# A change to a kernel

A Trainium2 kernel in Tile for eight cores. Each change is traced through the code before it is run; then its result is given, and at the end why.

## The inputs

From the reference program:

~~~python
kernel_name = 'mk_macaron_d1_jaxref_r8_d9d753'
~~~

The reference program's inputs, by name, type and shape, before any split over the cores:

~~~text
L0_attn_x: bfloat16 [32, 256, 128]
L0_attn_Wq: bfloat16 [128, 128]
L0_attn_Wk: bfloat16 [128, 128]
L0_attn_Wv: bfloat16 [128, 128]
L0_attn_Wo: bfloat16 [128, 128]
L0_attn_bo: bfloat16 [128]
L0_ffn_ln1_g: bfloat16 [128]
L0_ffn_ln1_b: bfloat16 [128]
L0_ffn_Wqkv: bfloat16 [128, 384]
L0_ffn_Wproj: bfloat16 [128, 128]
L0_ffn_ln2_g: bfloat16 [128]
L0_ffn_ln2_b: bfloat16 [128]
L0_ffn_Wgate: bfloat16 [128, 8]
L0_ffn_W1: bfloat16 [8, 128, 512]
L0_ffn_b1: bfloat16 [8, 512]
L0_ffn_W2: bfloat16 [8, 512, 128]
L0_ffn_b2: bfloat16 [8, 128]
~~~

## The kernel

This version passes the check below. Parts that the changes do not touch are left out, as marked.

~~~python
import math
import ml_dtypes
import numpy as np
import concourse.bass as bass
from concourse import mybir
from concourse.kernels.custom_comms.mesh import tile_mesh_allgather_device
dt = mybir.dt
AF = mybir.ActivationFunctionType
ALU = mybir.AluOpType
AX = mybir.AxisListType
F32, F16, BF16 = dt.float32, dt.float16, dt.bfloat16
GROUP = [list(range(8))]
EPS = 1e-5
CAPACITY = 2048.0
def input_shard_spec():
    return {}
def _f32_consts():
    p = np.arange(128)
    f = (p % 64) // 8 % 4
    inv = (1.0 / 10000.0 ** (np.arange(0, 8, 2, dtype=np.float32) / np.float32(8.0))).astype(np.float32)
    ang = np.arange(256, dtype=np.float32)[None, :] * inv[f][:, None]
    cos, sin = np.cos(ang), np.sin(ang)
    sc = np.float32(1.0 / math.sqrt(8.0))
    expw = np.tile(8.0 - np.arange(8, dtype=np.float32), (128, 1))
    return np.concatenate([cos * sc, sin * sc, cos, sin, expw], axis=1).astype(np.float32)
def _bf16_consts():
    p = np.arange(128)
    ident = np.eye(128)
    tri = (p[:, None] <= p[None, :]).astype(np.float64)
    ones = np.ones((128, 128))
    return np.concatenate([ident, tri, ones], axis=1).astype(ml_dtypes.bfloat16)
BIG = 60000.0
def _f16_consts():
    sel = np.zeros((128, 4, 2, 64))
    for hp in range(2):
        sel[48 + hp, :, hp, :] = 1.0
    r = np.arange(64)
    sel[64:, :, :] = BIG * np.eye(64)[:, None, None, :]
    tq = np.zeros((128, 64))
    tk = np.zeros((128, 64))
    tq[64:] = -BIG * (r[None, :] < r[:, None])
    tk[64:] = -BIG * (r[None, :] > r[:, None])
    return np.concatenate([sel.reshape(128, 512), tq, tk], axis=1).astype(np.float16)
# ... lines 44 to 46 left out
    def __init__(self, prio, gen, t, last):
        self.prio, self.gen, self.t, self.last, self.req = prio, gen, t, last, None
class Order:
    HOP, TABLE, BIAS = 0.2, 1.3, 0.15
    def __init__(self, tokens):
        self.free = {"pe": 0.0, "act": 0.0, "dve": 0.0, "pool": 0.0, "sp": 0.0}
        self.tokens = {k: [(0.0, f"{k}{i}") for i in range(n)] for k, n in tokens.items()}
        self.procs, self.cur, self.table = [], None, None
    def spawn(self, prio, gen):
        c = self.cur
        p = Proc(prio, gen, c.t if c else 0.0, c.last if c else None)
        self.procs.append(p)
        self.step(p, None)
    def step(self, p, value):
        keep, self.cur = self.cur, p
        try:
            p.req = p.gen.send(value)
        except StopIteration:
            self.procs.remove(p)
        self.cur = keep
    def delay(self, d):
        self.cur.t += d
    def fire(self, ev):
        ev.t = self.cur.t
    def put(self, token):
        self.tokens[token.rstrip("0123456789")].append((self.cur.t, token))
    def run(self):
        while self.procs:
            moved = True
            while moved:
                moved = False
                for p in list(self.procs):
                    if isinstance(p.req, Event) and p.req.t is not None:
                        p.t = max(p.t, p.req.t)
                        p.req = None
                        self.step(p, None)
                        moved = True
            best = None
            for p in self.procs:
                if p.req is None or isinstance(p.req, Event):
                    continue
                fastest = None
                for opt in p.req if isinstance(p.req, list) else (p.req,):
                    eng, d, tok, table = (opt + (None, None))[:4]
                    start = max(p.t + (0.0 if p.last == eng else self.HOP), self.free[eng])
                    if tok:
                        if not self.tokens[tok]:
                            continue
                        start = max(start, min(self.tokens[tok])[0] + self.HOP)
                    end = start + d + (self.BIAS if eng == "dve" else 0.0)
                    if fastest is None or end < fastest[0]:
                        fastest = (end, start, eng, d, tok, table)
                if fastest and (best is None or (fastest[1], p.prio) < best[0]):
                    best = ((fastest[1], p.prio), p) + fastest[2:]
            if best is None:
                assert not self.procs, [(p.prio, p.gen.__name__) for p in self.procs]
                return
            (start, _), p, eng, d, tok, table = best
            if table and table != self.table:
                self.table = table
                d += self.TABLE
            got = eng
            if tok:
                got = min(self.tokens[tok])
                self.tokens[tok].remove(got)
                got = got[1]
            p.t = self.free[eng] = start + d
            p.last = eng
            self.step(p, got)
def kernel(tc, ins, outs):
    nc = tc.nc
    V, S, G, T = nc.vector, nc.scalar, nc.gpsimd, nc.tensor
    out = outs[0]
    PS = bass.MemoryType.PSUM
    cf_d = nc.inline_tensor(_f32_consts(), name="cf32")
    cb_d = nc.inline_tensor(_bf16_consts(), name="cbf16")
    rk_d = nc.inline_tensor(
        np.repeat((np.arange(8)[None, :] < np.arange(8)[:, None]).astype(np.float32), 8, axis=1), name="rkmask"
    )
    ch_d = nc.inline_tensor(_f16_consts(), name="cf16")
    with (
        tc.manual_schedule(engines={mybir.EngineType.PE, mybir.EngineType.Activation, mybir.EngineType.DVE, mybir.EngineType.Pool}),
        tc.tile_pool(name="const", bufs=1) as cp,
        tc.tile_pool(name="state", bufs=1) as sp,
        tc.tile_pool(name="work", bufs=1) as wp,
        tc.tile_pool(name="small", bufs=3) as mp,
        tc.tile_pool(name="psum", bufs=1, space=PS) as psp,
    ):
        cb = cp.tile([128, 128 * 3], BF16, name="cb")
        nc.scalar.dma_start(out=cb[:], in_=cb_d[:, :])
        xin = [cp.tile([128, 4, 128], BF16, name=f"xin{j}") for j in range(2)]
        pid = nc.sync.partition_id()
        def load_x(j):
            xd = ins["L0_attn_x"][bass.ds(pid * 2 + 16 * j, 2), :, :].rearrange("b (q p) d -> p (b q) d", p=128)
            nc.sync.dma_start(out=xin[j][:], in_=xd)
        load_x(0)
        rows = cp.tile([36, 128], BF16, name="rows")
        for i, k in enumerate(["L0_ffn_ln1_g", "L0_ffn_ln1_b", "L0_ffn_ln2_g", "L0_ffn_ln2_b"]):
            nc.sync.dma_start(out=rows[32 + i : 33 + i, :], in_=ins[k][:].rearrange("(o d) -> o d", o=1))
        nc.sync.dma_start(out=rows[0:32, :], in_=ins["L0_ffn_b1"][:, :].rearrange("e (c f) -> (e c) f", f=128))
        wqkv = cp.tile([128, 384], BF16, name="wqkv")
        nc.scalar.dma_start(out=wqkv[:], in_=ins["L0_ffn_Wqkv"][:, :])
        ch = cp.tile([128, 640], F16, name="ch")
        nc.scalar.dma_start(out=ch[:], in_=ch_d[:, :])
        cf = cp.tile([128, 1024 + 8], F32, name="cf")
        nc.scalar.dma_start(out=cf[:], in_=cf_d[:, :])
        load_x(1)
        wproj = cp.tile([128, 128], BF16, name="wproj")
        nc.sync.dma_start(out=wproj[:], in_=ins["L0_ffn_Wproj"][:, :])
        wg = cp.tile([128, 8], BF16, name="wg")
        nc.sync.dma_start(out=wg[:], in_=ins["L0_ffn_Wgate"][:, :])
        bo = cp.tile([1, 128], BF16, name="bo")
        wa = cp.tile([128, 4, 128], BF16, name="wa")
        b2 = cp.tile([32, 4, 128], BF16, name="b2")
        rkm = cp.tile([128, 64], F32, name="rkm")
        w1 = cp.tile([128, 8, 512], BF16, name="w1")
        w2 = cp.tile([128, 8, 4, 128], BF16, name="w2")
        def load_rest():
            for e in range(0, 8, 2):
                yield ("sp", 1.0)
                nc.sync.dma_start(
                    out=w1[:, e : e + 2, :], in_=ins["L0_ffn_W1"][e : e + 2, :, :].rearrange("e d f -> d e f")
# ... lines 169 to 174 left out
            G.memset(b2[:], 0.0)
            yield ("sp", 3.0)
            for t in range(4):
                nc.sync.dma_start(out=b2[8 * t : 8 * t + 8, t, :], in_=ins["L0_ffn_b2"][:, :])
            nc.sync.dma_start(out=rkm[:], in_=rk_d[bass.ds(pid, 1), :].to_broadcast([128, 64]))
            yield ("sp", 2.5)
            for i, k in enumerate(["L0_attn_Wq", "L0_attn_Wk", "L0_attn_Wv", "L0_attn_Wo"]):
                nc.sync.dma_start(out=wa[:, i, :], in_=ins[k][:, :])
            nc.sync.dma_start(out=bo[:], in_=ins["L0_attn_bo"][:].rearrange("(o d) -> o d", o=1))
            O.delay(2.0)
            yield ("pool", 1.5)
            for j in range(2):
# ... lines 187 to 196 left out
        qd = [cp.tile([128, 2, 8, 256], F16, name=f"qd{j}") for j in range(3)]
        kz = [cp.tile([128, 8, 4, 2, 64], F16, name=f"kz{j}") for j in range(3)]
        kd = [cp.tile([128, 2, 8, 256], F16, name=f"kd{j}") for j in range(3)]
        qz = [cp.tile([128, 8, 4, 2, 64], F16, name=f"qz{j}") for j in range(3)]
        zsel = ch[:, 0:512].rearrange("p (o c) -> p o c", o=1).to_broadcast([128, 8, 512])
        def clear_copy(d):
            G.memset(d[:, 1, :, :].rearrange("p a t -> p (a t)").bitcast(F32), 0.0)
        def set_mask(eng, d, c0):
            m = ch[:, c0 : c0 + 64].rearrange("p (o c) -> p o c", o=1).to_broadcast([128, 32, 64])
            eng(d[:, 0, :, :].rearrange("p a (b t) -> p (a b) t", t=64), m)
        def set_select(eng, d):
            eng(d[:].rearrange("p a b h t -> p (a b h t)").rearrange("p (u c) -> p u c", c=512), zsel)
        nhalf = cp.tile([128, 8], F32, name="nhalf")
        V.memset(nhalf[:], -0.5)
        euler = cp.tile([128, 32], F32, name="euler")
        V.memset(euler[:], math.e)
        for d in (kd[0], kd[1]):
            clear_copy(d)
        id16 = cp.tile([128, 128], F16, name="id16")
        V.tensor_copy(id16[:], idb)
        id32 = cp.tile([128, 128], F32, name="id32")
        V.tensor_copy(id32[:], idb)
        scr = [nc.dram_tensor(f"scr{i}", [2, 2, 3, 8, 8, 256], F16) for i in range(12)]
        mscr = [nc.dram_tensor(f"mscr{i}", [2, 8, 4, 64], F16) for i in range(12)]
        vz = [cp.tile([128, 2, 4, 8, 18], F16, name=f"vz{j}") for j in range(2)]
        prob = [cp.tile([128, 6 * 512], F16, name=f"prob{i}") for i in range(2)]
        cols = cp.tile([128, 36], F32, name="cols")
        b1c = cols[:, 0:32].rearrange("p (e c) -> p e c", e=8)
        g1c, be1c, g2c, be2c = (cols[:, 32 + i : 33 + i] for i in range(4))
        perm = lambda a: a.rearrange("p (h i c) -> p h i c", h=2, i=8)
        wqr = cp.tile([128, 4, 128], BF16, name="wqr")
        wvf = cp.tile([128, 128], BF16, name="wvf")
        wap = cp.tile([128, 2, 128], BF16, name="wap")
        wv5 = wqkv[:].rearrange("p (c h s i) -> p s h i c", h=2, s=3, i=8)
        O = Order({"m": 2, "st": 3, "mx": 2, "po": 1, "front": 2, "ln": 2, "wv": 2})
        table = lambda n: [Event() for _ in range(n)]
        ready_m, ready_s, ready_v, ready_w = table(3), table(3), Event(), Event()
        fed, sent_hi, sent, loaded, filled, max_done, maxed, score_done = (table(12) for _ in range(8))
        valued = table(12)
        def bank(tok, shape, dtype=F32):
            return psp.tile(shape, dtype, tag=tok, name=tok)
        def prepare():
            O.delay(3.5)
            yield ("dve", 0.6)
            set_mask(V.tensor_copy, kd[0], 576)
            O.delay(2.0)
            tok = yield ("pe", 0.2, "m")
            prow = bank(tok, [128, 36], BF16)
            T.transpose(prow[:], rows[:], idb[0:36, 0:36])
            yield ("dve", 0.1)
            V.tensor_copy(cols[:], prow[:])
            prow = None
            O.put(tok)
            for j in (1, 0):
                yield ("dve", 0.9)
                r = perm(wqr[:, 2 * j + 1, :])
                for hp in range(2):
                    V.tensor_copy(perm(wqr[:, 2 * j, :])[:, hp, :, :], wv5[:, j, hp, :, :])
                    V.tensor_scalar(
# ... lines 256 to 281 left out
            set_mask(V.tensor_copy, qd[0], 512)
            yield ("act", 3.5)
            set_select(S.copy, kz[0])
            O.fire(ready_s[0])
            yield ("pool", 2.4)
            clear_copy(qd[1])
            clear_copy(kd[2])
            yield ("dve", 0.6)
            set_mask(V.tensor_copy, qd[1], 512)
            yield ("act", 3.5)
            set_select(S.copy, kz[1])
            O.fire(ready_s[1])
            yield ("pool", 4.0)
            set_mask(G.tensor_copy, kd[2], 576)
            yield ("act", 3.5)
            set_select(S.copy, qz[2])
            O.fire(ready_m[2])
            yield ("pool", 6.0)
            clear_copy(qd[2])
            set_mask(G.tensor_copy, qd[2], 512)
            for t_ in prob:
                G.memset(t_[:, 2048:3072].bitcast(F32), 0.0)
            yield ("act", 3.5)
            set_select(S.copy, kz[2])
            O.fire(ready_s[2])
        x = [sp.tile([128, 4, 128], F32, name=f"x{j}") for j in range(2)]
        xn = [sp.tile([128, 4, 128], F32, name=f"xn{j}") for j in range(2)]
        h2 = [sp.tile([128, 512], F16, name=f"h2_{j}") for j in range(2)]
        h2lo = [sp.tile([128, 512], F16, name=f"h2lo_{j}") for j in range(2)]
        saved = sp.tile([128, 8, 4, 128], F16, name="saved")
        def stats(src, double, k):
            yield ("dve", 0.4)
            st = wp.tile([128, 2, 6], F32, tag="bst" + k, name="bst")
            mv = wp.tile([128, 2, 2], F32, tag="mv" + k, name="mv")
            ve = wp.tile([128, 2, 2], F32, tag="ve" + k, name="ve")
            r = wp.tile([128, 2, 2], F32, tag="r" + k, name="r")
            for t in range(2):
                V.bn_stats(st[:, t, :], src[:, t, :])
            O.delay(0.1)
            yield ("dve", 0.15)
            for t in range(2):
                V.bn_aggr(mv[:, t, :], st[:, t, :])
            O.delay(0.1)
            yield ("dve", 0.15)
            V.tensor_scalar(out=ve[:, 0, :], in0=mv[:, :, 1], scalar1=EPS, scalar2=None, op0=ALU.add)
            if double:
                V.tensor_scalar(
                    out=ve[:, 1, :], in0=mv[:, :, 1], scalar1=1.0 + EPS, scalar2=EPS * EPS, op0=ALU.mult, op1=ALU.add
                )
            n = 2 if double else 1
            yield ("pool", 0.98 if double else 0.66)
            G.tensor_tensor(
                out=r[:, 0:n, :], in0=ve[:, 0:n, :], in1=nhalf[:, 0 : 2 * n].rearrange("p (a t) -> p a t", t=2), op=ALU.pow
            )
            return mv, r, ve[:, 1, :]
        def normalize(dst, src, mv, r, vec, k):
            yield ("dve", 0.1)
            nm = wp.tile([128, 2], F32, tag="nmr" + k, name="nmr")
            V.scalar_tensor_tensor(out=nm[:], in0=mv[:, :, 0], scalar=-1.0, in1=r, op0=ALU.mult, op1=ALU.mult)
            vec = (yield [("act", 0.78), ("dve", 0.6)]) == "dve"
            for t in range(2):
                if vec:
# ... lines 344 to 349 left out
        def turned(src, d32, gcol, bcol, vec):
            tok = yield ("pe", 0.3, "m")
            p = bank(tok, [128, 256])
            for t in range(2):
                T.transpose(p[:, 128 * t : 128 * t + 128], src[:, t, :], id32[:])
            vec = (yield [("act", 0.47), ("dve", 0.45)]) == "dve"
            if vec:
                if gcol is not None:
                    V.tensor_scalar(out=d32[:], in0=p[:], scalar1=gcol, scalar2=bcol, op0=ALU.mult, op1=ALU.add)
                else:
                    V.tensor_copy(d32[:], p[:])
            elif gcol is not None:
                S.activation(d32[:], p[:], AF.Identity, bias=bcol, scale=gcol)
            else:
                S.copy(d32[:], p[:])
            p = None
            O.put(tok)
        copy_on = {"dve": V.tensor_copy, "act": S.copy, "pool": G.tensor_copy}
        def split(hi, lo, d32, vec):
            copy_on[(yield [("dve", 0.2), ("act", 0.28)])](hi, d32[:])
            (V if (yield [("dve", 0.35), ("pool", 0.65)]) == "dve" else G).tensor_tensor(out=lo, in0=d32[:], in1=hi, op=ALU.subtract)
        SC = 1.0 / math.sqrt(8.0)
        GATHER = 8.0
        flat = lambda a: a.rearrange("p (o f) -> p o f", o=1)
        def front(A, b, vec):
# ... lines 375 to 378 left out
            src = A["src"][j][:, 2 * bb : 2 * bb + 2, :]
            k = yield ("dve", 0.0, "front")
            W = lambda shape, dtype, tag: wp.tile(shape, dtype, tag=tag + k, name=tag)
            mv, r, w_ = yield from stats(src, rope, k)
            xh = xn[j][:, 2 * bb : 2 * bb + 2, :] if rope else W([128, 2, 128], F32, "xh")
            yield from normalize(xh, src, mv, r[:, 1 if rope else 0, :], vec, k)
            if rope:
                A["scale"][b] = mp.tile([128, 2], F32, tag=f"scale{b}", name="scale")
# ... lines 387 to 391 left out
            yield from turned(xh, d32, g1c if rope else None, be1c, vec)
            h16, hlo = W([128, 256], F16, "h16"), W([128, 256], F16, "hlo")
            yield from split(h16[:], hlo[:], d32, vec)
            hl = W([128, 2, 3, 256], F16, "hl")
            sd = scr[idx]
            def send(w, a, b_):
                for hp in range(2):
                    yield ("sp", 0.5)
                    nc.sync.dma_start(
                        out=sd[w, hp, a:b_, :, :, :].rearrange("s i c t -> (i c) s t"),
                        in_=hl[64 * hp : 64 * hp + 64, w, a:b_, :],
                    )
            def lower(w, hi32, f):
                lo = hl[:, w, 1 if w else 2, :]
                if f is not None:
                    yield ("dve", 0.34)
                    V.scalar_tensor_tensor(out=lo, in0=hi32[0][:, w, :], scalar=f, in1=hl[:, w, 0, :], op0=ALU.mult, op1=ALU.subtract)
                else:
                    e_ = V if (yield [("dve", 0.35), ("pool", 0.65)]) == "dve" else G
                    e_.tensor_tensor(out=lo, in0=hi32, in1=hl[:, w, 0, :], op=ALU.subtract)
                copy_on[(yield [("dve", 0.13), ("pool", 0.35), ("act", 0.28)])](hl[:, w, 2 if w else 1, :], hl[:, w, 0, :])
# ... lines 413 to 437 left out
            else:
# ... lines 439 to 444 left out
                for w in (1, 0):
                    f = 1.0 if w else SC
                    if (yield [("dve", 0.33), ("act", 0.28)]) == "dve":
                        V.tensor_scalar(out=hl[:, w, 0, :], in0=p[:, w, :], scalar1=f, scalar2=None, op0=ALU.mult)
                    else:
# ... lines 450 to 452 left out
                def rest(tok):
                    for w in (1, 0):
                        yield from lower(w, held, 1.0 if w else SC)
                        if w == 0:
                            held.clear()
                            O.put(tok)
                        yield gate[w]
                        yield from send(w, 1, 3)
                        O.fire(gate[2 + w])
                O.spawn(O.cur.prio, rest(tok))
                for w in (1, 0):
                    yield from send(w, 0, 1)
# ... lines 465 to 468 left out
            if idx < 4:
                yield ready_v
            tok = yield ("pe", 0.15, "m")
            pv = bank(tok, [128, 2, 128])
            for t in range(2):
# ... lines 474 to 476 left out
            for hp in range(2):
                for kp in range(2):
                    copy_on[(yield [("dve", 0.2), ("act", 0.16)])](
                        vz[j][64 * hp : 64 * hp + 64, bb, kp::2, :, 9 * hp : 9 * hp + 8],
                        pv[64 * kp : 64 * kp + 64, :, :].rearrange("p k (c h i) -> p k c h i", h=2, i=8)[:, :, :, hp, :],
                    )
            pv = None
            O.put(tok)
            O.fire(valued[idx])
            for w in (1, 0):
                yield gate[2 + w]
            O.fire(sent[idx])
            O.put(k)
        def loads(idx):
            yield sent_hi[idx]
# ... lines 492 to 494 left out
            yield ready_m[n]
            O.delay(1.6)
            for hp in range(2):
                yield ("sp", 0.4)
                nc.sync.dma_start(
                    out=kd[n][8 * hp : 8 * hp + 8, :, :, :].rearrange("p c a t -> p c (a t)"),
                    in_=flat(sd[1, hp, 0, :, :, :].rearrange("i c t -> i (c t)")).to_broadcast([8, 2, 2048]),
                )
                yield ("sp", 0.55)
                nc.sync.dma_start(
                    out=qz[n][8 * hp : 8 * hp + 8, :, :, hp, :],
                    in_=sd[0, hp, 0, :, :, :].rearrange("i c (b t) -> i c b t", b=4),
                )
            O.delay(2.0)
            O.fire(loaded[idx])
        def loads_s(idx):
            yield sent[idx]
            yield loaded[idx]
            if idx >= 3:
                yield score_done[idx - 3]
            n, sd = idx % 3, scr[idx]
            yield ready_s[n]
            O.delay(1.6)
            yield ("sp", 0.4)
            nc.sync.dma_start(
                out=qd[n][0:48, :, :, :].rearrange("p c a t -> p c (a t)"),
                in_=flat(sd[0, :, :, :, :, :].rearrange("h s i c t -> (h s i) (c t)")).to_broadcast([48, 2, 2048]),
            )
            for hp in range(2):
                yield ("sp", 0.55)
                nc.sync.dma_start(
                    out=kz[n][24 * hp : 24 * hp + 24, :, :, hp, :],
                    in_=sd[1, hp, :, :, :, :].rearrange("s i c (b t) -> (s i) c b t", b=4),
                )
            O.delay(2.2)
            O.fire(filled[idx])
        def maxima():
            for idx in range(12):
                yield loaded[idx]
                raw = mp.tile([128, 2, 5, 8], F32, tag="raw", name="raw")
                box = []
                for n in range(10):
                    tok = yield ("pe", 0.27, "mx")
                    O.cur.prio = 10 * idx
                    O.spawn(10 * idx, reduce_bank(tok, idx, n, max_bank(tok, idx, n), raw, box))
                O.fire(max_done[idx])
        def max_bank(tok, idx, n):
            m_ = idx % 3
            gg, p = divmod(n, 5)
            mx = bank(tok, [128, 512])
            jobs = [(p, 3, 0), (p, 2, 256), (p, 0, 448)] if p < 4 else [(c, 1, 128 * c) for c in range(4)]
            for x_, (c, i, o) in enumerate(jobs):
                c += 4 * gg
                lw = qz[m_][:, c, i, :, :].rearrange("p h t -> p (h t)")
                if i:
                    T.matmul(
                        mx[:, o : o + 64 * i], lw, kd[m_][:, 1, c, 0 : 64 * i], start=x_ == 0, stop=False
                    )
                t0 = 64 * i
                T.matmul(
                    mx[:, o + 64 * i : o + 64 * i + 64], lw, kd[m_][:, 0, c, t0 : t0 + 64],
                    start=False, stop=x_ == len(jobs) - 1,
                )
            return mx
        def reduce_bank(tok, idx, n, mx, raw, box):
            gg, p = divmod(n, 5)
            yield ("dve", 0.6)
            V.tensor_reduce(
                out=raw[:, gg, p, :], in_=mx[:].rearrange("p (s k) -> p s k", k=64), axis=AX.X, op=ALU.max, negate=True
            )
            mx = None
            O.put(tok)
            box.append(n)
            if len(box) < 10:
                return
            O.delay(0.1)
            yield ("dve", 0.4)
            nm = mp.tile([128, 2, 4, 4], F16, tag="nm", name="nm")
            V.tensor_copy(nm[:, :, :, 0], raw[:, :, 0:4, 7])
            V.tensor_reduce(out=nm[:, :, :, 3], in_=raw[:, :, 0:4, 0:4], axis=AX.X, op=ALU.min)
            V.tensor_reduce(out=nm[:, :, :, 2], in_=raw[:, :, 0:4, 4:7], axis=AX.X, op=ALU.min)
            V.tensor_reduce(
                out=nm[:, :, :, 1], in_=raw[:, :, 4, :].rearrange("p g (c s) -> p g c s", s=2), axis=AX.X, op=ALU.min
            )
            ms = mscr[idx]
            tok = yield ("pe", 0.1, "m")
            pn = bank(tok, [32, 128], F16)
            T.transpose(pn[:], nm[:].rearrange("p g c i -> p (g c i)"), id16[:])
            e_ = yield [("act", 0.16), ("dve", 0.13)]
            nmT = wp.tile([32, 128], F16, tag=f"nmT{idx % 6}", name="nmT")
            copy_on[e_](nmT[:], pn[:])
            pn = None
            O.put(tok)
            if idx >= 3:
                yield score_done[idx - 3]
            yield ready_s[idx % 3]
            yield ("pool", 0.55)
            G.dma_start(
                out=ms[:, :, :, :].rearrange("h c i q -> (c i) h q"), in_=nmT[:].rearrange("p (h q) -> p h q", h=2)
            )
            O.delay(1.7)
            yield ("pool", 0.55)
            G.dma_start(
                out=qd[idx % 3][48:50, :, :, :].rearrange("p c a t -> p c (a t)"),
                in_=flat(ms[:, :, :, :].rearrange("h c i q -> h (c i q)")).to_broadcast([2, 2, 2048]),
            )
            O.delay(2.6)
            O.fire(maxed[idx])
        def score_bank(tok, idx, gg, p):
            m_ = idx % 3
            st = bank(tok, [128, 512])
            if p < 4:
                jobs = [(p, 0, 0, 1, 0), (p, 0, 1, 3, 64), (p, 1, 2, 2, 256), (p, 2, 2, 1, 384), (p, 2, 3, 1, 448)]
            else:
                jobs = [(c, kb, kb, 1, 128 * c + 32 * (kb - 1)) for c in range(4) for kb in (1, 3)]
            for x_, (c, kb, qb, n, o) in enumerate(jobs):
                c += 4 * gg
                t0 = 64 * qb
                T.matmul(
                    st[:, o : o + 64 * n], kz[m_][:, c, kb, :, :].rearrange("p h t -> p (h t)"),
                    qd[m_][:, 0 if kb == qb else 1, c, t0 : t0 + 64 * n], start=x_ == 0, stop=x_ == len(jobs) - 1,
                )
            return st
        def exp_bank(tok, st, p, pr, box, done):
            yield ("act", 0.48, None, "exp")
            if p < 4:
                S.activation(pr[:, 512 * p : 512 * p + 512], st[:], AF.Exp)
            else:
                zp = pr[:, 2048:3072].rearrange("p (s z q) -> p s z q", z=2, q=64)
                S.activation(zp[:, :, 1, :], st[:].rearrange("p (s q) -> p s q", q=64), AF.Exp)
            st = None
            O.put(tok)
            box.append(p)
            if len(box) == 5:
                O.fire(done)
        def pv_pair(b, gg, p, pr, po):
            j, bb = divmod(b, 2)
            c = 4 * gg + p
            o, z = 512 * p, 2048 + 256 * p
            first = c == 0
            for qt, kb, o_ in (
                (0, 0, o), (0, 1, z), (1, 0, o + 128), (1, 1, o + 256), (1, 2, o + 384), (1, 3, z + 128),
            ):
                T.matmul(
                    po[:, qt, c, :], pr[:, o_ : o_ + 128], vz[j][:, bb, kb, c, :], start=first, stop=c == 7 and kb == 3,
                )
                first = False
        used = [[Event(), Event()]]
        def scores(A):
            expd = [[Event(), Event()] for _ in range(4)]
            weighed = table(8)
            O.spawn(O.cur.prio, weigh(A, expd, weighed))
            before = A["before"]
            if before is not None:
                yield before
            for b in range(4):
# ... lines 651 to 684 left out
        def weigh_end(A, b, tok, po):
# ... lines 686 to 688 left out
            rl = wp.tile([128, 2, 16, 1], F32, tag="rl" + k, name="rl")
# ... lines 690 to 692 left out
            on = wp.tile([128, 2, 16, 8], F16, tag="on" + k, name="on")
# ... lines 694 to 701 left out
            oT = wp.tile([128, 256], F16, tag="oT" + k, name="oT")
# ... lines 703 to 717 left out
        def tl(tag, dtype=F32):
            return mp.tile([128, 4, 8], dtype, tag=tag, name=tag)
        bc = lambda a: a.rearrange("p (t o) -> p t o", o=1).to_broadcast([128, 4, 8])
        ew = expw.rearrange("p (o e) -> p o e", o=1).to_broadcast([128, 4, 8])
        def onehot(src, mxv, tag):
# ... lines 723 to 730 left out
            wm = mp.tile([128, 4], F32, tag=tag + "m", name=tag + "m")
# ... lines 732 to 738 left out
        def route(j, box, tok, mkb, ge, exp_ok):
# ... lines 740 to 746 left out
            mx1 = mp.tile([128, 4], F32, tag="mx1", name="mx1")
# ... lines 748 to 754 left out
            def power():
                if exp_ok():
                    yield ("act", 0.12)
                    S.activation(ee[:], ex[:], AF.Exp)
                else:
                    yield ("pool", 5.5)
                    G.tensor_tensor(out=ee[:], in0=euler[:].rearrange("p (t e) -> p t e", t=4), in1=ex[:], op=ALU.pow)
                O.fire(powered)
# ... lines 763 to 769 left out
            mx2 = mp.tile([128, 4], F32, tag="mx2", name="mx2")
# ... lines 771 to 774 left out
            mkb[j] = mp.tile([128, 4, 8], BF16, tag=f"mkb{j}", name="mkb")
            V.tensor_tensor(out=mkb[j][:], in0=oh1[:], in1=oh2[:], op=ALU.add)
            def gates():
                yield powered
                yield ("dve", 0.1)
                sm = mp.tile([128, 4], F32, tag="sm", name="sm")
# ... lines 781 to 783 left out
                rs_ = mp.tile([128, 4], F32, tag="rs_", name="rs_")
# ... lines 785 to 787 left out
                g_ = mp.tile([128, 4, 8], F32, tag=f"ge{j}", name="ge")
# ... lines 789 to 796 left out
        def ffn(ly, finish, src):
            A = {
# ... lines 799 to 802 left out
            turned_ = table(4)
            def emit(b, box, tok):
                j, bb = divmod(b, 2)
                xs = xn[j][:, 2 * bb : 2 * bb + 2, :]
# ... lines 807 to 813 left out
                box.clear()
                O.put(tok)
                O.spawn(O.cur.prio, after(b, j, bb, xs, cs))
            def after(b, j, bb, xs, cs):
                vec = b == 3
                k = yield ("dve", 0.0, "ln")
                mv, r, _ = yield from stats(xs, False, k)
                xh = wp.tile([128, 2, 128], F32, tag="xh" + k, name="xh")
                yield from normalize(xh, xs, mv, r[:, 0, :], vec, k)
                d32 = wp.tile([128, 256], F32, tag="d32" + k, name="d32")
                yield from turned(xh, d32, g2c, be2c, vec)
                yield from split(h2[j][:, cs], h2lo[j][:, cs], d32, vec)
                O.put(k)
                O.fire(turned_[b])
                if bb == 0:
                    return
                yield turned_[b - 1]
                tok = yield ("pe", 0.15, "m")
                pg = bank(tok, [128, 4, 8])
                for t in range(4):
                    ts_ = slice(128 * t, 128 * t + 128)
                    T.matmul(pg[:, t, :], h2[j][:, ts_], wg[:], start=t == 0, stop=False)
                for t in range(4):
                    ts_ = slice(128 * t, 128 * t + 128)
                    T.matmul(pg[:, t, :], h2lo[j][:, ts_], wg[:], start=False, stop=t == 3)
                O.spawn(O.cur.prio, settle(j))
                box, pg = [pg], None
                yield from route(j, box, tok, mkb, ge, lambda: not A["gelu"])
                O.fire(masked[j])
            A["emit"], masked = emit, table(2)
            def settle(j):
                yield masked[j]
                tok = yield ("pe", 0.1, "m")
                tot = bank(tok, [128, 8])
                for t in range(4):
                    T.matmul(tot[:], oneb, mkb[j][:, t, :], start=t == 0, stop=t == 3)
                yield ("dve", 0.1)
                mine = mp.tile([128, 8], F32, tag="mine", name="mine")
                V.tensor_copy(mine[:], tot[:])
                tot = None
                O.put(tok)
                every = mp.tile([128, 8, 8], F32, tag=f"every{j}", name="every")
                tile_mesh_allgather_device(tc, every[:], mine[:], "R p f -> S p R f", replica_groups=GROUP)
                t_gather = O.cur.t + GATHER
                tok = yield ("pe", 0.1, "m")
                pc = bank(tok, [128, 4, 8])
                T.matmul(pc[:], trib, mkb[j][:], start=True, stop=False)
                for d in range(1, 4):
                    T.matmul(pc[:, d:4, :], oneb, mkb[j][:, 0 : 4 - d, :], start=False, stop=d == 3)
                yield ("dve", 0.1)
                cn = mp.tile([128, 4, 8], F32, tag=f"cn{j}", name="cn")
                V.tensor_copy(cn[:], pc[:])
                pc = None
                O.put(tok)
                O.cur.t = max(O.cur.t, t_gather)
                yield ge["done"][j]
                if j == 0:
                    yield ("dve", 0.25)
                    A["room"] = mp.tile([128, 8], F32, tag="room", name="room")
                    V.tensor_reduce(out=A["room"][:], in_=every[:].rearrange("p r e -> p e r"), axis=AX.X, op=ALU.add)
                    V.tensor_scalar(
                        out=A["room"][:], in0=A["room"][:], scalar1=-1.0, scalar2=CAPACITY, op0=ALU.mult, op1=ALU.add
                    )
                yield ("dve", 0.14)
                wev = mp.tile([128, 8, 8], F32, tag="wev", name="wev")
                V.tensor_tensor(out=wev[:], in0=every[:], in1=rkm[:].rearrange("p (r e) -> p r e", r=8), op=ALU.mult)
                O.delay(0.12)
                yield ("dve", 0.14)
                off = mp.tile([128, 8], F32, tag="off", name="off")
                V.tensor_reduce(out=off[:], in_=wev[:].rearrange("p r e -> p e r"), axis=AX.X, op=ALU.add)
                O.delay(0.12)
                yield ("dve", 0.08)
                lim = mp.tile([128, 1, 8], F32, tag="lim", name="lim")
                if j == 0:
                    V.tensor_scalar(out=lim[:, 0, :], in0=off[:], scalar1=-1.0, scalar2=CAPACITY, op0=ALU.mult, op1=ALU.add)
                else:
                    V.tensor_tensor(out=lim[:, 0, :], in0=A["room"][:], in1=off[:], op=ALU.subtract)
                O.delay(0.12)
                yield ("dve", 0.1)
                keep = tl("keep")
                V.tensor_tensor(out=keep[:], in0=cn[:], in1=lim[:].to_broadcast([128, 4, 8]), op=ALU.is_le)
                O.delay(0.12)
                yield ("dve", 0.1)
                gk = mp.tile([128, 4, 8], F32, tag=f"gk{j}", name="gk")
                V.tensor_tensor(out=gk[:], in0=ge[j][:], in1=keep[:], op=ALU.mult)
                kept[j] = gk
                aside, A["aside"][j] = A["aside"][j], []
                def put_in():
                    for e in aside:
                        yield ("dve", 1.05)
                        combine(j, e, saved[:, e, :, :])
                    O.fire(A["emptied"][j])
                O.spawn(O.cur.prio + 1, put_in())
                tok = yield ("pe", 0.13, "m")
                pgt = bank(tok, [32, 128])
                T.transpose(pgt[:], gk[:].rearrange("p t e -> p (t e)"), id32[:])
                yield ("dve", 0.2)
                geT = mp.tile([32, 128], F16, tag=f"geT{j}", name="geT")
                V.tensor_copy(geT[:], pgt[:])
                pgt = None
                O.put(tok)
                tok = yield ("pe", 0.3, "m")
                pb2 = bank(tok, [128, 4, 128])
                T.matmul(pb2[:], geT[:], b2[:], start=True, stop=True)
                yield ("dve", 0.6)
                V.tensor_tensor(out=xn[j][:], in0=xn[j][:], in1=pb2[:], op=ALU.add)
                pb2 = None
                O.put(tok)
                one_less(j)
            def combine(j, e, y):
                for t in range(4):
                    V.scalar_tensor_tensor(
                        out=xn[j][:, t, :], in0=y[:, t, :], scalar=kept[j][:, t, e : e + 1], in1=xn[j][:, t, :],
                        op0=ALU.mult, op1=ALU.add,
                    )
                one_less(j)
            left = [9, 9]
            def one_less(j):
                left[j] -= 1
                if left[j] == 0:
                    finish(j)
            A["aside"], A["emptied"], A["gelu"] = [[], []], table(2), False
            def moe():
                units = [(j, e) for j in range(2) for e in range(8)]
                gelued, read = table(16), table(16)
                def prio(j):
                    return 40 * ly + 35 + 50 * j
                def second():
                    for i, (j, e) in enumerate(units):
                        O.cur.prio = prio(j)
                        yield gelued[i]
                        hm = prob[i % 2][:, 0:2048].rearrange("p (c t) -> p c t", c=4)
                        if j:
                            yield A["emptied"][0]
                        tok = None
                        for c in range(4):
                            if tok is None:
                                tok = yield ("pe", 0.27, "mx")
                                pe = bank(tok, [128, 4, 128])
                            else:
                                yield ("pe", 0.27)
                            for f in range(4):
                                T.matmul(
                                    pe[:, c, :], hm[:, f, 128 * c : 128 * c + 128], w2[:, e, f, :],
                                    start=c == 0 and f == 0, stop=c == 3 and f == 3,
                                )
                        O.fire(read[i])
                        O.spawn(prio(j), gather(j, e, pe, tok))
                        pe = None
                    O.fire(A["done"])
                def gather(j, e, pe, tok):
                    yield ("dve", 1.05 if j in kept else 0.6)
                    if j in kept:
                        combine(j, e, pe)
                    else:
                        V.tensor_copy(saved[:, e, :, :], pe[:])
                        A["aside"][j].append(e)
                    pe = None
                    O.put(tok)
                def gelu(tok, ph, hm, c, e, i, box):
                    yield ("act", 0.59, None, "gelu")
                    S.activation(hm[:, c, :], ph[:], AF.Gelu, bias=b1c[:, e, c : c + 1])
                    ph = None
                    O.put(tok)
                    box.append(c)
                    if len(box) == 4:
                        O.fire(gelued[i])
                yield A["scored"]
                A["gelu"] = True
                O.spawn(prio(0), second())
                for i, (j, e) in enumerate(units):
                    O.cur.prio = prio(j)
                    yield A["weighed"][6 + i] if i < 2 else read[i - 2]
                    yield turned_[2 * j]
                    yield turned_[2 * j + 1]
                    hm = prob[i % 2][:, 0:2048].rearrange("p (c t) -> p c t", c=4)
                    box = []
                    for c in range(4):
                        tok = yield ("pe", 0.27, "st")
                        ph = bank(tok, [128, 512])
                        T.matmul(ph[:], w1[:, e, 128 * c : 128 * c + 128], h2[j][:], start=True, stop=True)
                        O.spawn(prio(j), gelu(tok, ph, hm, c, e, i, box))
                        ph = None
            A["moe"] = moe
            return A
        def finish_first(j):
            V.scalar_tensor_tensor(out=x[j][:], in0=xn[j][:], scalar=0.5, in1=xin[j][:], op0=ALU.mult, op1=ALU.add)
            for bb in range(2):
                O.fire(fed[4 + 2 * j + bb])
        def emit_mid(b, box, tok):
            j, bb = divmod(b, 2)
            xs = x[j][:, 2 * bb : 2 * bb + 2, :]
            yield ("dve", 0.34)
            V.tensor_tensor(out=xs, in0=xs, in1=box[0][:], op=ALU.add)
            box.clear()
            O.put(tok)
            O.fire(fed[8 + b])
        od = out[:, :, :].rearrange("(j b) (q p) d -> p j (b q) d", j=2, p=128)
        def finish_last(j):
            xo = sp.tile([128, 512], BF16, name=f"xo{j}")
# ... lines 1014 to 1018 left out
            tile_mesh_allgather_device(tc, gat, xo[:], "R p f -> S p R f", replica_groups=GROUP)
            for n, q in enumerate((nc.sync, nc.gpsimd, nc.sync, nc.gpsimd)):
                q.dma_start(
                    out=od[:, j, 8 * n : 8 * n + 8, :],
                    in_=gat[:, 2 * n : 2 * n + 2, :].rearrange("p r (t d) -> p (r t) d", t=4),
                )
        def seq(A):
            yield from scores(A)
# ... lines 1027 to 1032 left out
        for b in range(4):
            fed[b].t = 6.5
        O.spawn(5, prepare())
        O.spawn(90, load_rest())
        for A in (A1, A2, A3):
            for b in range(4):
                idx = 4 * A["ly"] + b
                O.spawn(10 * idx + 3, front(A, b, idx < 2 or 4 <= idx < 8))
                O.spawn(10 * idx, loads(idx))
                O.spawn(10 * idx + 1, loads_s(idx))
        O.spawn(0, maxima())
        for A in (A1, A2, A3):
            O.spawn(1, seq(A))
        for A in (A1, A3):
            O.spawn(35, A["moe"]())
        O.run()
~~~

## The check

Each version is built for the chip and then run in the instruction-level simulator with its race detector on. The run must end, and the outputs must be finite and agree with the reference within bounds. A version can fail by a data race, a semaphore race, a deadlock, NaN or inf, wrong values, a read of memory that it has not written, or a refusal by the build. The simulator fills memory that was never written with NaN and refuses most reads of bytes that still belong to an earlier tile. Tile gives a tile its slot at its first write; tiles of one tag take their slots in the order in which the code first writes them, while other ready work may be reordered; a deadlock over slots is found when the kernel is built.

## Change 1, to the kernel above

~~~diff
--- before.py
+++ after.py
@@ -129,7 +129,7 @@
         tc.tile_pool(name="const", bufs=1) as cp,
         tc.tile_pool(name="state", bufs=1) as sp,
         tc.tile_pool(name="work", bufs=1) as wp,
-        tc.tile_pool(name="small", bufs=3) as mp,
+        tc.tile_pool(name="small", bufs=2) as mp,
         tc.tile_pool(name="psum", bufs=1, space=PS) as psp,
     ):
         cb = cp.tile([128, 128 * 3], BF16, name="cb")
@@ -228,7 +228,7 @@
         wvf = cp.tile([128, 128], BF16, name="wvf")
         wap = cp.tile([128, 2, 128], BF16, name="wap")
         wv5 = wqkv[:].rearrange("p (c h s i) -> p s h i c", h=2, s=3, i=8)
-        O = Order({"m": 2, "st": 3, "mx": 2, "po": 1, "front": 2, "ln": 2, "wv": 2})
+        O = Order({"m": 2, "st": 3, "mx": 2, "po": 1, "front": 2, "ln": 2, "wv": 2, "cp": 1})
         table = lambda n: [Event() for _ in range(n)]
         ready_m, ready_s, ready_v, ready_w = table(3), table(3), Event(), Event()
         fed, sent_hi, sent, loaded, filled, max_done, maxed, score_done = (table(12) for _ in range(8))
@@ -308,7 +308,7 @@
         xn = [sp.tile([128, 4, 128], F32, name=f"xn{j}") for j in range(2)]
         h2 = [sp.tile([128, 512], F16, name=f"h2_{j}") for j in range(2)]
         h2lo = [sp.tile([128, 512], F16, name=f"h2lo_{j}") for j in range(2)]
-        saved = sp.tile([128, 8, 4, 128], F16, name="saved")
+        saved = sp.tile([128, 4, 4, 128], F16, name="saved")
         def stats(src, double, k):
             yield ("dve", 0.4)
             st = wp.tile([128, 2, 6], F32, tag="bst" + k, name="bst")
@@ -528,15 +528,20 @@
                 )
             O.delay(2.2)
             O.fire(filled[idx])
+        VIA_ACT = tuple(range(12))
         def maxima():
             for idx in range(12):
                 yield loaded[idx]
                 raw = mp.tile([128, 2, 5, 8], F32, tag="raw", name="raw")
+                copied = None
+                if idx in VIA_ACT:
+                    yield ("pe", 0.0, "cp")
+                    copied = wp.tile([128, 5, 512], BF16, tag="copied", name="copied")
                 box = []
-                for n in range(10):
+                for n in (0, 5, 1, 6, 2, 7, 3, 8, 4, 9):
                     tok = yield ("pe", 0.27, "mx")
                     O.cur.prio = 10 * idx
-                    O.spawn(10 * idx, reduce_bank(tok, idx, n, max_bank(tok, idx, n), raw, box))
+                    O.spawn(10 * idx, reduce_bank(tok, idx, n, max_bank(tok, idx, n), raw, copied, box))
                 O.fire(max_done[idx])
         def max_bank(tok, idx, n):
             m_ = idx % 3
@@ -556,16 +561,36 @@
                     start=False, stop=x_ == len(jobs) - 1,
                 )
             return mx
-        def reduce_bank(tok, idx, n, mx, raw, box):
+        def reduce_bank(tok, idx, n, mx, raw, copied, box):
             gg, p = divmod(n, 5)
-            yield ("dve", 0.6)
-            V.tensor_reduce(
-                out=raw[:, gg, p, :], in_=mx[:].rearrange("p (s k) -> p s k", k=64), axis=AX.X, op=ALU.max, negate=True
-            )
+            if copied is not None and gg == 0:
+                yield ("act", 0.48)
+                S.copy(copied[:, p, :], mx[:])
+            else:
+                yield ("dve", 0.6)
+                V.tensor_reduce(
+                    out=raw[:, gg, p, :], in_=mx[:].rearrange("p (s k) -> p s k", k=64), axis=AX.X, op=ALU.max, negate=True
+                )
             mx = None
             O.put(tok)
             box.append(n)
-            if len(box) < 10:
+            if copied is not None and p == 4 and gg == 0:
+                c = copied[:].rearrange("p b (s k) -> p (b s) k", k=64)
+                for k, d in ((32, 0.75), (16, 0.4), (8, 0.25)):
+                    O.delay(0.1)
+                    yield ("dve", d)
+                    V.tensor_tensor(out=c[:, :, 0:k], in0=c[:, :, 0:k], in1=c[:, :, k : 2 * k], op=ALU.max)
+                O.delay(0.1)
+                yield ("dve", 0.4)
+                V.tensor_reduce(
+                    out=raw[:, 0, :, :].rearrange("p b s -> p (b s)"), in_=c[:, :, 0:8], axis=AX.X, op=ALU.max, negate=True
+                )
+                copied = c = None
+                O.put("cp0")
+                box.append("tree")
+                if len(box) < 11:
+                    return
+            elif len(box) < (11 if idx in VIA_ACT else 10):
                 return
             O.delay(0.1)
             yield ("dve", 0.4)
@@ -899,9 +924,9 @@
                 kept[j] = gk
                 aside, A["aside"][j] = A["aside"][j], []
                 def put_in():
-                    for e in aside:
+                    for s_, e in enumerate(aside):
                         yield ("dve", 1.05)
-                        combine(j, e, saved[:, e, :, :])
+                        combine(j, e, saved[:, s_, :, :])
                     O.fire(A["emptied"][j])
                 O.spawn(O.cur.prio + 1, put_in())
                 tok = yield ("pe", 0.13, "m")
@@ -966,7 +991,7 @@
                     if j in kept:
                         combine(j, e, pe)
                     else:
-                        V.tensor_copy(saved[:, e, :, :], pe[:])
+                        V.tensor_copy(saved[:, len(A["aside"][j]), :, :], pe[:])
                         A["aside"][j].append(e)
                     pe = None
                     O.put(tok)
~~~

### Trace

1. The hunks in order.
 - Pool `small` (`mp`) goes from 3 to 2 slots per tag.
 - `Order` gets a token kind `cp` with one token.
 - `saved` shrinks from 8 to 4 slabs.
 - `maxima` takes `cp`, makes a `copied` tile [128, 5, 512] BF16 in `wp` (one slot), and issues the banks as 0, 5, 1, 6, 2, 7, 3, 8, 4, 9.
 - `reduce_bank` copies the gg=0 banks on ScalarE into `copied` and runs a max tree into `raw[:, 0]`. The box count becomes 11.
 - `put_in` and `gather` index `saved` by position instead of by `e`.

2. Space. `saved` goes from 8·4·128·2 = 8192 bytes per partition to 4096. `copied` adds 5·512·2 = 5120. The net is +1024, and one slot fewer for every `mp` tag gives back more: `raw` 320, `every0` and `every1` 256 each, `wev` 256, `gk0` and `gk1` 128 each, before padding. There is no growth to sum.

3. Tree shapes. `c` is [128, 40, 64], since (b s) = 5·8. The k=32 step takes the max of 0:32 and 32:64 into 0:32. The k=16 step uses 0:16 and 16:32, and the k=8 step uses 0:8 and 8:16. The final reduce reads `c[:, :, 0:8]` and gives 40 values. `raw[:, 0, :, :]` is 5·8 = 40 contiguous values with index 8p+s, the same order as (b s). Output and in0 are the same bytes at each step and in1 is disjoint, so no partial overlap arises. The dependencies between steps are on one tile and are tracked.

4. Operand legality. `S.copy(copied[:, p, :], mx[:])` reads fp32 PSUM and writes BF16 to SBUF, and the Trainium skill's 4-byte write rule concerns PSUM outputs only. The tree is VectorE with two SBUF inputs starting at partition 0, so the different-quadrant hazard does not apply. Max is not accumulation, and the last reduce writes F32.

5. Does BF16 rounding of the maximum spoil values? Masked entries reach about -BIG² = -3.6e9, which BF16 holds. The maximum goes through `nm` in F16 to rows 48:50 of `qd`, so it is one subtracted term per query, shared by all its keys. A relative error of 2^-8 scales numerator and row sum alike if normalisation divides by that sum. The division is in left-out lines of `weigh_end`. The old route rounded to F16 as well, so a slightly inexact maximum was already tolerated, and a modest overshoot of exp above 1 fits F16.

6. Can the tree run before all five copies are emitted? Two `mx` tokens exist, so when bank 4 is issued at most one earlier bank is open, 8 or 3. If it is 3, its ScalarE request has the earlier time, and on a tie the earlier spawned process wins because `best` is replaced only on strictly less. Copy 3 therefore precedes copy 4, and 0 to 2 are long done. Every byte the tree reads is written first.

7. Box count. Ten bank numbers plus "tree" make 11. If bank 9 is reduced before the tree ends, it sees 10 and returns, and the tree process sees 11 and falls through. If bank 9 comes after, the tree process sees 10 and returns, and bank 9 reaches 11. Exactly one process continues in either case, and `raw[:, 1, p]` and `raw[:, 0]` are then both full.

8. Can `cp` hang? `O.put("cp0")` strips the digit and returns to "cp". Index n+1 takes it only after the tree of n, which needs only DVE, so each wait has a later giver. `maxima` sets `copied = None` before the next tile.

9. Could the old `copied` still be held when the next one is first written, with only one slot? The code drops names (`mx = None`, `copied = c = None`) before returning tokens, so references may matter. Frames for banks 0 to 3 and 5 to 8 return early. Only a bank 9 process that finishes last would keep its parameter through the `score_done` wait. Run it: copy 4 ends at t and returns its `mx` token, and bank 9 is issued near t+0.2 and asks DVE near t+0.67. Tree step 1 runs about t+0.3 to 1.05. Step 2 carries `O.delay(0.1)`, so it could start at 1.15 while bank 9 could start at 1.05, and bank 9 goes first. With DVE busy from a gather, a tie goes to tree step 1, and bank 9 again enters the 0.1 gap before step 2. The mixture's `second` competes for `mx` at priority 75 or more, while `maxima` carries 10·idx and wins equal starts. The tree is last on these paths, and its process has dropped both names.

10. Two slots for `raw` and `nm`. `raw` 2 takes the slot of `raw` 0 and `raw` 3 that of `raw` 1. The `cp` token makes index n+2 start after the tree of n+1, while the `nm` reads of n come right after its own tree at better priority. If frames count, those of 0 and 1 wait for no score and end after two Pool DMAs. `raw` 2 needs `ready_m[2]`, which fires after `ready_s[0]` and `ready_s[1]`. For 4 to 7, `fed` comes from `finish_first`, after the first layer's scores. For 8 to 11 it comes from `emit_mid`: index 9 against the frame of 7 needs `score_done[4]`, and index 11 against that of 9 needs `score_done[6]`, both earlier.

11. Other `mp` tags. `ge0`, `mkb0`, `gk0`, `cn0`, `every0` (and the `1` forms) and `room` have one tile per mixture layer. A1 and A3 are those that run `moe`, so two tiles meet two slots. `mine`, `wev`, `off`, `lim`, `keep` and `sm` have two per layer, and the third comes in A3, long after A1's first use. `scale{b}` is made only where `rope` is true. The line defining it is left out; two layers would fit.

12. `saved` with four slabs. The slab is `len(A["aside"][j])`, read just before the append, so positions are 0, 1, 2, … and `put_in` enumerates the same list. Once `kept[j]` is set nothing is appended. For j=1, `yield A["emptied"][0]` holds `second` until j=0's slabs have been read, and one tile's WAR is tracked.

13. Can five experts be set aside? Slab 4 would be out of bounds. Each expert costs four GELUs, 4·0.59 = 2.36, so five gathers end about 12 after `moe` begins. For j=0 the settle starts after batch 1, while `moe` waits for `scored` and `weighed[6]`, so much of the 8.0 gather is spent beforehand. For j=1 the units start about 19 after scoring; batch 3 needs normalisation, routing with a possible 5.5 pow on Pool, and 8.0, roughly 20. A few set aside is the estimate in each half. Parts of `scores`, `weigh` and `route` are left out, so the count cannot be made exact.

14. Weighing. Tree, counts, tokens and slots close. The riskiest new access is `saved[:, len(A["aside"][j]), :, :]`, bounded by the early setting of `kept[j] = gk` rather than by an assertion. The riskiest slot is `copied`, closed by `O.put("cp0")` after the last tree read. The forecast is a pass, with the slab count the main remaining doubt.

Verdict before the run: it passes the check (chance of passing: 71 in 100).

### Result

The version passed the check.

## Why change 1 passed

A near version deadlocked:

~~~text
concourse.bass_interp.DeadlockException: Deadlock detected!
Tile copied_956 (needed by I-1083, InstTensorCopy from kernel.py::565) is waiting for a slot of tag 'copied' (without tag= or offset=, a tile's tag is its name) of pool 'work' (bufs=1); all of that tag's slots are held by copied_632.
Tile mx0_1096 (needed by I-1097, InstMatmult from kernel.py::552) is waiting for a slot of tag 'mx0' (without tag= or offset=, a tile's tag is its name) of pool 'psum' (bufs=1); all of that tag's slots are held by mx0_980.
If the tiles on a line above must be live at the same time, raise bufs= for their tag or give some of them another tag.
[cut]
~~~

From that version to this one:

~~~diff
--- before.py
+++ after.py
@@ -229,5 +229,5 @@
         wap = cp.tile([128, 2, 128], BF16, name="wap")
         wv5 = wqkv[:].rearrange("p (c h s i) -> p s h i c", h=2, s=3, i=8)
-        O = Order({"m": 2, "st": 3, "mx": 2, "po": 1, "front": 2, "ln": 2, "wv": 2})
+        O = Order({"m": 2, "st": 3, "mx": 2, "po": 1, "front": 2, "ln": 2, "wv": 2, "cp": 1})
         table = lambda n: [Event() for _ in range(n)]
         ready_m, ready_s, ready_v, ready_w = table(3), table(3), Event(), Event()
@@ -534,5 +534,8 @@
                 yield loaded[idx]
                 raw = mp.tile([128, 2, 5, 8], F32, tag="raw", name="raw")
-                copied = wp.tile([128, 5, 512], F16, tag="copied", name="copied") if idx in VIA_ACT else None
+                copied = None
+                if idx in VIA_ACT:
+                    yield ("pe", 0.0, "cp")
+                    copied = wp.tile([128, 5, 512], BF16, tag="copied", name="copied")
                 box = []
                 for n in (0, 5, 1, 6, 2, 7, 3, 8, 4, 9):
@@ -583,6 +586,10 @@
                     out=raw[:, 0, :, :].rearrange("p b s -> p (b s)"), in_=c[:, :, 0:8], axis=AX.X, op=ALU.max, negate=True
                 )
+                copied = c = None
+                O.put("cp0")
                 box.append("tree")
-            if len(box) < (10 if copied is None else 11):
+                if len(box) < 11:
+                    return
+            elif len(box) < (11 if idx in VIA_ACT else 10):
                 return
             O.delay(0.1)
~~~

The easiest place to break is the single slot of `copied` (pool `work`, `bufs=1`). Each index writes a new tile there, and Tile can hand the slot over only once the old tile is finished with.

In the near version no token made an index wait for the tree of the one before. `maxima` made the next `copied` straight after `yield loaded[idx]`. The message shows the result: `copied_956`, needed by I-1083, waits for the slot held by `copied_632`, and the matmul I-1097 waits for `mx0_980`. Counted from the hunk headers, line 565 of that version is the `S.copy`; likely it is the one that empties that bank, so the tensor engine stalls as well. The message does not say which accesses held `copied_632`; likely tree reads not yet emitted when the next index made its first copy.

This version shuts that way with the token. `yield ("pe", 0.0, "cp")` comes before the tile is made, and `O.put("cp0")` comes only after the last tree read has been emitted and `copied = c = None` has dropped that process's names. The next index's first copy therefore follows all reads of the old tile in code order. The rule that one slot serves one tile at a time is in the message. F16 also became BF16, which the message does not involve.

On a chip. No chip run of this version is shown, and a pass in the simulator leaves that open.

The trace in hindsight. The forecast was right. Step 8 decided it: the token returns after the tree.

Step 9 is false where it says `second` competes "at priority 75 or more". `prio(j)` is `40 * ly + 35 + 50 * j`, so layer 0 with j=0 gives 35, below `maxima`'s 40 at index 4. The conclusion survives by another route: `fed[4]` and `fed[5]` are fired by `finish_first(0)`, after the j=0 half, and the j=1 half carries 85.

Step 9's timeline is an estimate. Step 13 guessed the number set aside and rested on left-out lines of `scores`, `weigh` and `route`; the pass indicates that four slabs suffice in this schedule. Step 5's division and step 11's `scale{b}` condition also rested on left-out lines.

To carry over. When a one-slot tile is remade for each index by interleaved generators, check that a token taken before the tile is made returns only after its last read is emitted.
